# Prologue order of the degree statistics on the Vector engine, and the bias hand-over to GpSimd, in a four-stage graph residual-norm kernel

A Trainium2 kernel in raw Bass, reviewed for correctness before it was run.

## The reference

~~~python
import numpy as np
import jax
import jax.numpy as jnp
def _softmax(x, axis=-1):
    return jax.nn.softmax(x, axis=axis)
def _gelu(x):
    return jax.nn.gelu(x, approximate=True)
def _silu(x):
    return jax.nn.silu(x)
def _sigmoid(x):
    return jax.nn.sigmoid(x)
def _layernorm(x, axis=-1, eps=1e-05):
    m = jnp.mean(x, axis=axis, keepdims=True)
    v = jnp.var(x, axis=axis, keepdims=True)
    return (x - m) / jnp.sqrt(v + eps)
def _scatter_add(tgt, idx, src, axis=0):
    return tgt.at[idx].add(src)
def _segment_sum(src, seg, n):
    return jax.ops.segment_sum(src, seg, n)
kernel_name = 'mk_adj_resnorm_d4_adj_r2_fe28ea'
def setup_inputs(seed: int=0):
    np.random.seed(seed)
    _w = jnp.asarray
    def _rec_inputs():
        import jax
        import jax.numpy as jnp
        _gk = jax.random.key(seed)
        x = -0.0005207 + 1.001 * jax.random.normal(jax.random.fold_in(_gk, 1), (16, 512, 64), jnp.float32)
        _w = (1.0 + jnp.arange(512, dtype=jnp.float32)) ** (-0.5)
        _w = _w / _w.mean()
        _pij = jnp.clip(0.03125 * _w[:, None] * _w[None, :], 0.0, 1.0)
        _a = jax.random.uniform(jax.random.fold_in(_gk, 2), (16, 512, 512)) < _pij
        _a = jnp.logical_or(_a, jnp.eye(512, dtype=bool))
        _af = _a.astype(jnp.float32)
        _af = _af * jax.random.uniform(jax.random.fold_in(_gk, 3), (16, 512, 512), jnp.float32, 0.05, 1)
        adj = _af
        return (x, adj)
    x, adj = _rec_inputs()
    def _L0_gnn_setup():
        import jax, jax.numpy as jnp
        import numpy as np
        key = jax.random.key(seed)
        k1, k2 = jax.random.split(key)
        B, N, D = (8, 2048, 64)
        x = jax.random.normal(k1, (B, N, D), dtype=jnp.float32)
        A = jax.random.uniform(k2, (B, N, N), dtype=jnp.float32)
        return {'x': x, 'A': A}
    _L0_gnn_all = _L0_gnn_setup()
    _L0_gnn_in = {k: v for k, v in _L0_gnn_all.items() if k in ()}
    del _L0_gnn_all
    def _L1_gnn_setup():
        import jax, jax.numpy as jnp
        import numpy as np
        B, N, F_IN, F_OUT = (32, 1024, 64, 64)
        key = jax.random.key(seed)
        k1, k2, k3 = jax.random.split(key, 3)
        vertices = jax.random.normal(k1, (B, N, F_IN), dtype=jnp.float32)
        g_mat = jax.random.uniform(k2, (B, N, N), dtype=jnp.float32)
        W = jax.random.normal(k3, (F_OUT, F_IN), dtype=jnp.float32) * (1.0 / np.sqrt(F_IN))
        return {'vertices': vertices, 'g_mat': g_mat, 'W': W}
    _L1_gnn_all = _L1_gnn_setup()
    _L1_gnn_in = {k: v for k, v in _L1_gnn_all.items() if k in ('W',)}
    del _L1_gnn_all
    def _L2_gnn_setup():
        import jax, jax.numpy as jnp
        import numpy as np
        K_ORDERS = 4
        def _cheb_forward(inputs, graph, weight, bias):
            B, N, C = inputs.shape
            eye = jnp.eye(N, dtype=graph.dtype)
            d = jnp.sum(graph, axis=-1) ** (-0.5)
            L = eye[None] - d[:, :, None] * graph * d[:, None, :]
            polys = [jnp.broadcast_to(eye, (B, N, N)), L]
            for _ in range(2, K_ORDERS):
                polys.append(2.0 * jnp.matmul(L, polys[-1]) - polys[-2])
            mul_L = jnp.stack(polys[:K_ORDERS], axis=0)
            prop = jnp.einsum('kbnm,bmc->kbnc', mul_L, inputs)
            out = jnp.einsum('kbnc,kcd->bnd', prop, weight[:, 0])
            return out + bias
        key = jax.random.key(seed)
        k1, k2, k3 = jax.random.split(key, 3)
        B, N, C, D = (8, 512, 64, 64)
        inputs = jax.random.normal(k1, (B, N, C), dtype=jnp.float32)
        graph = jax.random.uniform(k2, (B, N, N), dtype=jnp.float32)
        weight = jax.random.normal(k3, (K_ORDERS, 1, C, D), dtype=jnp.float32) * (2.0 / (C + D)) ** 0.5
        bias = jnp.zeros((1, 1, D), dtype=jnp.float32)
        return {'inputs': inputs, 'graph': graph, 'weight': weight, 'bias': bias}
    _L2_gnn_all = _L2_gnn_setup()
    _L2_gnn_in = {k: v for k, v in _L2_gnn_all.items() if k in ('weight', 'bias')}
    del _L2_gnn_all
    def _L3_gnn_setup():
        import jax, jax.numpy as jnp
        import numpy as np
        B, L, F = (8, 2048, 64)
        key = jax.random.key(seed)
        k1, k2, k3, k4 = jax.random.split(key, 4)
        text = jax.random.normal(k1, (B, L, F), dtype=jnp.float32)
        adj = jax.random.uniform(k2, (B, L, L), dtype=jnp.float32)
        weight = jax.random.normal(k3, (F, F), dtype=jnp.float32) * (1.0 / np.sqrt(F))
        bias = jax.random.normal(k4, (F,), dtype=jnp.float32) * 0.01
        return {'text': text, 'adj': adj, 'weight': weight, 'bias': bias}
    _L3_gnn_all = _L3_gnn_setup()
    _L3_gnn_in = {k: v for k, v in _L3_gnn_all.items() if k in ('weight', 'bias')}
    del _L3_gnn_all
    return {'x': x, 'adj': adj, 'L1_gnn_W': _L1_gnn_in['W'], 'L2_gnn_weight': _L2_gnn_in['weight'], 'L2_gnn_bias': _L2_gnn_in['bias'], 'L3_gnn_weight': _L3_gnn_in['weight'], 'L3_gnn_bias': _L3_gnn_in['bias']}
def reference(x, adj, L1_gnn_W, L2_gnn_weight, L2_gnn_bias, L3_gnn_weight, L3_gnn_bias):
    import jax
    import jax.numpy as jnp
    def _L0_gnn_ref(x, A):
        import jax, jax.numpy as jnp
        import numpy as np
        deg = jnp.clip(jnp.sum(A, axis=2, keepdims=True), 1.0, None)
        A_norm = A / deg
        messages = jnp.matmul(A_norm, x)
        return messages
    def _L1_gnn_ref(vertices, g_mat, W):
        import jax, jax.numpy as jnp
        import numpy as np
        B, N, F_IN, F_OUT = (32, 1024, 64, 64)
        agg = jnp.einsum('bnm,bmf->bnf', g_mat, vertices)
        out = jnp.einsum('bnf,of->bno', agg, W)
        return out
    def _L2_gnn_ref(inputs, graph, weight, bias):
        import jax, jax.numpy as jnp
        import numpy as np
        K_ORDERS = 4
        def _cheb_forward(inputs, graph, weight, bias):
            B, N, C = inputs.shape
            eye = jnp.eye(N, dtype=graph.dtype)
            d = jnp.sum(graph, axis=-1) ** (-0.5)
            L = eye[None] - d[:, :, None] * graph * d[:, None, :]
            polys = [jnp.broadcast_to(eye, (B, N, N)), L]
            for _ in range(2, K_ORDERS):
                polys.append(2.0 * jnp.matmul(L, polys[-1]) - polys[-2])
            mul_L = jnp.stack(polys[:K_ORDERS], axis=0)
            prop = jnp.einsum('kbnm,bmc->kbnc', mul_L, inputs)
            out = jnp.einsum('kbnc,kcd->bnd', prop, weight[:, 0])
            return out + bias
        return _cheb_forward(inputs, graph, weight, bias)
    def _L3_gnn_ref(text, adj, weight, bias):
        import jax, jax.numpy as jnp
        import numpy as np
        B, L, F = (8, 2048, 64)
        hidden = jnp.einsum('blf,fo->blo', text, weight)
        out = jnp.einsum('bij,bjo->bio', adj, hidden)
        return out + bias
    x = _layernorm(x + _L0_gnn_ref(x, adj), axis=-1)
    x = _layernorm(x + _L1_gnn_ref(x, adj, L1_gnn_W), axis=-1)
    x = _layernorm(x + _L2_gnn_ref(x, adj, L2_gnn_weight, L2_gnn_bias), axis=-1)
    x = _layernorm(x + _L3_gnn_ref(x, adj, L3_gnn_weight, L3_gnn_bias), axis=-1)
    return x
_drawn_inputs = setup_inputs
def setup_inputs(seed=0):
    import zlib
    import numpy as np
    out = dict(_drawn_inputs(seed))
    spreads = {'L2_gnn_bias': (0.0, 0.1)}
    factors = {'L3_gnn_bias': 8.0}
    for name, (base, spread) in spreads.items():
        noise = np.random.default_rng([zlib.crc32(name.encode()), seed]).standard_normal(out[name].shape)
        drawn = base * np.exp(spread * noise) if base else spread * noise
        out[name] = jnp.asarray(drawn.astype(out[name].dtype))
    for name, factor in factors.items():
        out[name] = (out[name] * factor).astype(out[name].dtype)
    return out
~~~

## The kernel before

This version deadlocked:

~~~text
DeadlockException: Deadlock detected!
simulate(): machine quiescent with 54 timeline(s) still parked — deadlock:
  core 0 I-1703: parked on SemWait { wait: SyncWait { sync_type: semaphore, id: 126, ant_name: Some("y_done"), wait_mode: sem_ge_imm, wait_value: Some(1), wait_reg: None }, receive_overhead_ns: 8 }
  core 0 I-1705: parked on DeviceAcquire { device: Engine { engine: Activation, component: WAIT_STAGE }, role: OTHER, parts: DeviceParts { mask: 65535, mode: 0 } }
  core 0 I-1707: parked on DeviceAcquire { device: Engine { engine: Activation, component: WAIT_STAGE }, role: OTHER, parts: DeviceParts { mask: 65535, mode: 0 } }
  core 0 I-2509: parked on SemWait { wait: SyncWait { sync_type: semaphore, id: 118, ant_name: Some("rows_summed"), wait_mode: sem_ge_imm, wait_value: Some(12), wait_reg: None }, receive_overhead_ns: 7 }
  core 0 I-2510: parked on DeviceAcquire { device: Engine { engine: DVE, component: WAIT_STAGE }, role: OTHER, parts: DeviceParts { mask: 65535, mode: 0 } }
  core 0 I-2512: parked on DeviceAcquire { device: Engine { engine: DVE, component: WAIT_STAGE }, role: OTHER, parts: DeviceParts { mask: 65535, mode: 0 } }
  core 0 I-2514: parked on DeviceAcquire { device: Engine { engine: DVE, component: WAIT_STAGE }, role: OTHER, parts: DeviceParts { mask: 65535, mode: 0 } }
  core 0 I-341: parked on DeviceAcquire { device: Engine { engine: PE, component: WAIT_STAGE }, role: OTHER, parts: DeviceParts { mask: 65535, mode: 0 } }
[cut]
~~~

~~~python
import concourse.bass as bass
from concourse import mybir
from contextlib import ExitStack
F32 = mybir.dt.float32
F32R = mybir.dt.float32r
BF16 = mybir.dt.bfloat16
ALU = mybir.AluOpType
ACT = mybir.ActivationFunctionType
AX = mybir.AxisListType
SLOTS = 4
EPS = 1e-5
MEAN, LINEAR, CHEB0, XT, CHEB1, CHEB2, CONV = range(7)
STAGES = 7
NORMS = {MEAN: 0, LINEAR: 1, CHEB2: 2, CONV: 3}
OPERANDS = {MEAN: 0, LINEAR: 1, CHEB0: 2, CHEB1: 3, CHEB2: 4, CONV: 5}
FEEDS = {MEAN: LINEAR, LINEAR: CHEB0, CHEB0: CHEB1, CHEB1: CHEB2, CHEB2: CONV}
PARTS = {MEAN: 0, CHEB0: 1, CHEB1: 2, CHEB2: 3}
JOB_STAGES = (LINEAR, CHEB0, XT, CHEB1)
def resnorm_kernel(nc, x, adj, w1, w2, b2, w3, b3, out):
    graphs, nodes, feat = x.shape
    P = 128
    tiles = nodes // P
    jobs = SLOTS * tiles
    groups = graphs // SLOTS
    steps = STAGES * SLOTS
    wide = 2 * feat
    assert wide == P and graphs % SLOTS == 0
    a_view = adj.rearrange("b (t p) m -> b p t m", p=P)
    x_view = x.rearrange("b (t p) f -> b p t f", p=P)
    out_view = out.rearrange("b (t p) f -> b p t f", p=P)
    ctx = ExitStack()
    with ctx:
        def sb(name, shape, dt=F32):
            return ctx.enter_context(nc.sbuf_tensor(name, shape, dt))
        def sem(name):
            return ctx.enter_context(nc.semaphore(name))
        a_rows = [sb(f"a_rows{g}", [P, tiles, nodes]) for g in range(SLOTS)]
        at_hi = sb("at_hi", [P, 2, SLOTS, tiles, nodes], F32R)
        at_lo = sb("at_lo", [P, 2, SLOTS, tiles, nodes], F32R)
        centred = [sb(f"centred{g}", [P, tiles, feat]) for g in range(SLOTS)]
        xf = [sb(f"xf{g}", [P, tiles, feat]) for g in range(SLOTS)]
        xb = [sb(f"xb{g}", [P, tiles, feat]) for g in range(SLOTS)]
        x_over_d = [sb(f"x_over_d{g}", [P, tiles, feat]) for g in range(SLOTS)]
        dx = [sb(f"dx{g}", [P, tiles, feat]) for g in range(SLOTS)]
        operand = [sb(f"operand{g}", [P, tiles, wide], F32R) for g in range(SLOTS)]
        y = [sb(f"y{g}", [P, tiles, feat]) for g in range(SLOTS)]
        part = sb("part", [P, tiles, feat])
        square = sb("square", [P, tiles, feat])
        pt_sb = [sb(f"pt_sb{r}", [P, nodes]) for r in range(2)]
        summed = sb("summed", [P, nodes], BF16)
        cols = SLOTS * tiles
        rowsum = sb("rowsum", [P, cols])
        clipped = sb("clipped", [P, cols])
        inv_deg = sb("inv_deg", [P, cols])
        inv_sum = sb("inv_sum", [P, cols])
        d = sb("d", [P, cols])
        inv_d = sb("inv_d", [P, cols])
        feat_sum = sb("feat_sum", [P, cols])
        variance = sb("variance", [P, cols])
        var_eps = sb("var_eps", [P, cols])
        rstd = sb("rstd", [P, cols])
        minus_half = sb("minus_half", [P, cols])
        eps = sb("eps", [P, cols])
        ident = sb("ident", [P, P])
        fold_m = {s: sb(f"fold_m{s}", [P, wide]) for s in OPERANDS}
        fold_v0 = sb("fold_v0", [P, wide])
        w1_rows = sb("w1_rows", [feat, wide])
        w2_sb = sb("w2_sb", [P, 4, feat])
        b2_sb = sb("b2_sb", [P, 1, feat])
        b3_sb = sb("b3_sb", [P, 1, feat])
        w_sum = sb("w_sum", [P, 8])
        w_tmp = sb("w_tmp", [P, 2, feat])
        pt = [ctx.enter_context(nc.psum_tensor(f"pt{r}", [P, nodes], F32)) for r in range(2)]
        turned = [ctx.enter_context(nc.psum_tensor(f"turned{r}", [P, nodes], F32)) for r in range(2)]
        folded = [ctx.enter_context(nc.psum_tensor(f"folded{g}", [P, tiles, wide], F32))
                  for g in range(SLOTS)]
        a_loaded = [sem(f"a_loaded{g}") for g in range(SLOTS)]
        x_loaded = [sem(f"x_loaded{g}") for g in range(SLOTS)]
        xf_free = [sem(f"xf_free{g}") for g in range(SLOTS)]
        weights_loaded = sem("weights_loaded")
        turned_done = sem("turned_done")
        product_done = sem("product_done")
        fold_done = sem("fold_done")
        w1_turned = sem("w1_turned")
        at_hi_done = sem("at_hi_done")
        rows_summed = sem("rows_summed")
        pt_copied = sem("pt_copied")
        squared = sem("squared")
        hi_done = sem("hi_done")
        at_lo_done = sem("at_lo_done")
        feat_summed = sem("feat_summed")
        centred_done = sem("centred_done")
        part_done = sem("part_done")
        y_done = sem("y_done")
        cheb_done = sem("cheb_done")
        variance_done = sem("variance_done")
        norm_done = sem("norm_done")
        dx_done = sem("dx_done")
        lo_done = sem("lo_done")
        clip_done = sem("clip_done")
        stats_done = sem("stats_done")
        eyes_done = sem("eyes_done")
        setup_done = sem("setup_done")
        ident_started = sem("ident_started")
        ident_done = sem("ident_done")
        var_done = sem("var_done")
        rstd_done = sem("rstd_done")
        biased_done = sem("biased_done")
        over_d_done = sem("over_d_done")
        d_done = sem("d_done")
        inv_d_done = sem("inv_d_done")
        def step_count(i, s, g):
            return i * steps + s * SLOTS + g + 1
        def norm_count(i, s, g):
            return i * (len(NORMS) * SLOTS) + NORMS[s] * SLOTS + g + 1
        def operand_count(i, s, g):
            return i * (len(OPERANDS) * SLOTS) + OPERANDS[s] * SLOTS + g + 1
        def part_count(i, s, g):
            return i * (len(PARTS) * SLOTS) + PARTS[s] * SLOTS + g + 1
        def cheb_count(i, s, g):
            return i * (2 * SLOTS) + (s == CHEB1) * SLOTS + g + 1
        def biased_count(i, s, g):
            return i * (2 * SLOTS) + (s == CHEB2) * SLOTS + g + 1
        def slot_count(i, g):
            return i * SLOTS + g + 1
        def job_count(i, job):
            return i * jobs + job + 1
        def cols_of(t, g):
            return t[:, g * tiles:(g + 1) * tiles]
        def by_row(t, g):
            return cols_of(t, g).unsqueeze(2).broadcast_to([P, tiles, feat])
        def steps_of(i, last_group):
            own = [(i, s, g) for s in range(LINEAR, STAGES) for g in range(SLOTS)]
            return own if last_group else own + [(i + 1, MEAN, g) for g in range(SLOTS)]
        def job_at(s, g, last_group):
            if last_group or s not in JOB_STAGES:
                return None
            return JOB_STAGES.index(s) * SLOTS + g
        EYES = (MEAN, CHEB0, CHEB1, CHEB2)
        SETUP_STEPS = 21
        block = ctx.enter_context(nc.Block())
        @block.sync
        def _(sp):
            def load_a(p, g):
                sp.dma_start(a_rows[g][:, :, :], a_view[p * SLOTS + g]).then_inc(a_loaded[g], 16)
            def load_x(p, g):
                sp.dma_start(centred[g][:, :, :], x_view[p * SLOTS + g]).then_inc(x_loaded[g], 16)
            def reload_a(p):
                for g in range(SLOTS):
                    sp.wait_ge(turned_done, job_count(p - 1, g * tiles + tiles - 1))
                    sp.wait_ge(rows_summed, job_count(p - 1, g * tiles + tiles - 1))
                    load_a(p, g)
            def reload_x(p):
                for g in range(SLOTS):
                    sp.wait_ge(y_done, norm_count(p - 1, MEAN, g))
                    load_x(p, g)
            def store(i):
                for g in range(SLOTS):
                    sp.wait_ge(norm_done, norm_count(i, CONV, g))
                    sp.dma_start(out_view[i * SLOTS + g], xf[g][:, :, :]).then_inc(xf_free[g], 16)
            for g in range(SLOTS):
                load_a(0, g)
                load_x(0, g)
            reload_a(1)
            with sp.Fori(0, groups - 2) as i:
                reload_x(i + 1)
                reload_a(i + 2)
                store(i)
            reload_x(groups - 1)
            store(groups - 2)
            store(groups - 1)
            for g in range(SLOTS):
                sp.wait_ge(xf_free[g], 16 * groups + 16)
        @block.tensor
        def _(pe):
            def turn(p, job):
                g, c = job // tiles, job % tiles
                if c == 0:
                    pe.wait_ge(a_loaded[g], 16 * p + 16)
                if not isinstance(p, int) or job >= 2:
                    pe.wait_ge(at_lo_done, job_count(p, job) - 2)
                for t in range(tiles):
                    last = nc.tensor.transpose(turned[job % 2][:, t * P:(t + 1) * P],
                                               a_rows[g][:, t, c * P:(c + 1) * P], ident[:, :])
                last.then_inc(turned_done, 1)
            def product(i, s, g):
                r = g % 2
                if not isinstance(i, int) or s != MEAN or g >= 2:
                    pe.wait_ge(pt_copied, step_count(i, s, g) - 2)
                if s == XT:
                    pe.wait_ge(over_d_done, slot_count(i, g))
                    for u in range(tiles // 2):
                        last = nc.tensor.transpose(pt[r][:, u * P:(u + 1) * P],
                                                   x_over_d[g][:, 2 * u:2 * u + 2, :], ident[:, :])
                    last.then_inc(product_done, 1)
                    return
                if s == MEAN:
                    pe.wait_ge(at_lo_done, job_count(i, g * tiles + tiles - 1))
                pe.wait_ge(lo_done, operand_count(i, s, g))
                for c in range(tiles):
                    for a in (at_hi, at_lo):
                        last = nc.tensor.matmul(pt[r][:, :], operand[g][:, c, :], a[:, i % 2, g, c, :],
                                                start=(c == 0 and a is at_hi),
                                                stop=(c == tiles - 1 and a is at_lo))
                last.then_inc(product_done, 1)
            def fold(i, s, g):
                r = g % 2
                pe.wait_ge(pt_copied, step_count(i, s, g))
                if (s, g) == (LINEAR, 0):
                    pe.wait_ge(setup_done, SETUP_STEPS)
                if s == XT:
                    pe.wait_ge(part_done, part_count(i, CHEB0, g))
                    for u in range(tiles // 2):
                        last = nc.tensor.matmul(folded[g][:, 2 * u:2 * u + 2, feat:wide],
                                                pt_sb[r][:, u * P:(u + 1) * P], fold_v0[:, :],
                                                start=False, stop=False, skip_group_check=True)
                    last.then_inc(fold_done, 1)
                    return
                for t in range(tiles):
                    last = nc.tensor.matmul(folded[g][:, t, :], pt_sb[r][:, t * P:(t + 1) * P],
                                            fold_m[s][:, :],
                                            start=(t == 0 and s not in (CHEB1, CHEB2)),
                                            stop=(t == tiles - 1), skip_group_check=True)
                last.then_inc(fold_done, 1)
            def turn_slot(g):
                for c in range(tiles):
                    turn(0, g * tiles + c)
            pe.wait_ge(ident_done, 1)
            turn_slot(0)
            turn_slot(1)
            product(0, MEAN, 0)
            turn_slot(2)
            pe.wait_ge(eyes_done, len(EYES))
            fold(0, MEAN, 0)
            product(0, MEAN, 1)
            turn_slot(3)
            fold(0, MEAN, 1)
            product(0, MEAN, 2)
            pe.wait_ge(weights_loaded, 16 * 8)
            pe.wait_ge(at_lo_done, jobs)
            nc.tensor.transpose(turned[0][:, 0:feat], w1_rows[:, :], ident[0:feat, 0:feat]).then_inc(w1_turned, 1)
            fold(0, MEAN, 2)
            product(0, MEAN, 3)
            def group(i, last_group):
                before = (i, MEAN, SLOTS - 1)
                for step in steps_of(i, last_group):
                    product(*step)
                    job = job_at(*step[1:], last_group)
                    if job is not None:
                        turn(i + 1, job)
                    fold(*before)
                    before = step
                if last_group:
                    fold(*before)
            with pe.Fori(0, groups - 1) as i:
                group(i, False)
            group(groups - 1, True)
        @block.scalar
        def _(act):
            act.dma_start(w1_rows[:, 0:feat], w1).then_inc(weights_loaded, 16)
            act.dma_start(w1_rows[:, feat:wide], w1).then_inc(weights_loaded, 16)
            for half in (0, feat):
                act.dma_start(w2_sb[half:half + feat, :, :],
                              w2.rearrange("k o c d -> c (k o) d")).then_inc(weights_loaded, 16)
                act.dma_start(fold_m[CONV][half:half + feat, 0:feat], w3).then_inc(weights_loaded, 16)
            act.dma_start(b2_sb[:, 0, :], b2[0, 0, :].partition_broadcast(P)).then_inc(weights_loaded, 16)
            act.dma_start(b3_sb[:, 0, :], b3.partition_broadcast(P)).then_inc(weights_loaded, 16)
            def turned_hi(p, job):
                g, c = job // tiles, job % tiles
                act.wait_ge(turned_done, job_count(p, job))
                nc.scalar.activation(at_hi[:, p % 2, g, c, :], turned[job % 2][:, :],
                                     ACT.Copy).then_inc(at_hi_done, 1)
            def sum_rows(p, job):
                g, t = job // tiles, job % tiles
                if t == 0:
                    act.wait_ge(a_loaded[g], 16 * p + 16)
                if g == 0 and t == 0 and not isinstance(p, int):
                    act.wait_ge(stats_done, p * SLOTS)
                    act.wait_ge(inv_d_done, p * SLOTS)
                if not (isinstance(p, int) and p == 0 and job == 0):
                    act.wait_ge(rows_summed, job_count(p, job) - 1)
                nc.scalar.activation(summed[:, :], a_rows[g][:, t, :], ACT.Copy,
                                     accum_out=rowsum[:, job:job + 1]).then_inc(rows_summed, 1)
            def copy_pt(i, s, g):
                r = g % 2
                act.wait_ge(product_done, step_count(i, s, g))
                if not isinstance(i, int) or s != MEAN or g >= 2:
                    act.wait_ge(fold_done, step_count(i, s, g) - 2)
                n = nodes if s != XT else tiles // 2 * P
                nc.scalar.activation(pt_sb[r][:, 0:n], pt[r][:, 0:n], ACT.Copy).then_inc(pt_copied, 1)
            def square_y(i, s, g):
                act.wait_ge(y_done, norm_count(i, s, g))
                nc.scalar.activation(square[:, :, :], y[g][:, :, :], ACT.Square,
                                     scale=feat ** -0.5).then_inc(squared, 1)
            def hi_first(p, g):
                act.wait_ge(centred_done, slot_count(p, g))
                if not isinstance(p, int):
                    act.wait_ge(product_done, step_count(p - 1, CONV, g))
                nc.scalar.activation(operand[g][:, :, 0:feat], centred[g][:, :, :],
                                     ACT.Copy).then_inc(hi_done, 1)
            def hi(i, s, g):
                if s == LINEAR:
                    act.wait_ge(dx_done, slot_count(i, g))
                    src = dx[g]
                elif s in (CHEB0, CHEB1):
                    act.wait_ge(cheb_done, cheb_count(i, s, g))
                    src = xf[g]
                else:
                    act.wait_ge(norm_done, norm_count(i, s, g))
                    src = xf[g]
                act.wait_ge(product_done, step_count(i, s, g))
                nc.scalar.activation(operand[g][:, :, 0:feat], src[:, :, :], ACT.Copy).then_inc(hi_done, 1)
            def hi_slot(g):
                hi_first(0, g)
                for c in range(tiles):
                    turned_hi(0, g * tiles + c)
            def sum_slot(g):
                for t in range(tiles):
                    sum_rows(0, g * tiles + t)
            hi_slot(0)
            sum_slot(0)
            hi_slot(1)
            copy_pt(0, MEAN, 0)
            sum_slot(1)
            hi_slot(2)
            square_y(0, MEAN, 0)
            copy_pt(0, MEAN, 1)
            sum_slot(2)
            hi_slot(3)
            square_y(0, MEAN, 1)
            hi(0, MEAN, 0)
            copy_pt(0, MEAN, 2)
            sum_slot(3)
            square_y(0, MEAN, 2)
            hi(0, MEAN, 1)
            copy_pt(0, MEAN, 3)
            square_y(0, MEAN, 3)
            hi(0, MEAN, 2)
            def group(i, last_group):
                steps_now = steps_of(i, last_group)
                def incoming(n):
                    copy_pt(*steps_now[n])
                    job = job_at(*steps_now[n][1:], last_group)
                    if job is not None:
                        turned_hi(i + 1, job)
                incoming(0)
                incoming(1)
                before = (i, MEAN, SLOTS - 1)
                for n, step in enumerate(steps_now):
                    _, s, g = step
                    if s in NORMS:
                        square_y(*step)
                    if before[1] in FEEDS:
                        hi(*before)
                    if s == CONV and not last_group:
                        hi_first(i + 1, g)
                    job = job_at(s, g, last_group)
                    if job is not None:
                        sum_rows(i + 1, job)
                    if n + 2 < len(steps_now):
                        incoming(n + 2)
                    before = step
            with act.Fori(0, groups - 1) as i:
                group(i, False)
            group(groups - 1, True)
        @block.vector
        def _(dve):
            count = [0]
            def setup(ins):
                count[0] += 1
                ins.then_inc(setup_done, 1)
                dve.wait_ge(setup_done, count[0])
            def sum_feat(p, g):
                dve.wait_ge(x_loaded[g], 16 * p + 16)
                nc.vector.tensor_reduce(cols_of(feat_sum, g), centred[g][:, :, :], AX.X, ALU.add)\
                    .then_inc(feat_summed, 1)
            def centre(p, g):
                dve.wait_ge(feat_summed, slot_count(p, g))
                nc.vector.scalar_tensor_tensor(centred[g][:, :, :], by_row(feat_sum, g), -1.0 / feat,
                                               centred[g][:, :, :], ALU.mult, ALU.add)\
                    .then_inc(centred_done, 1)
            def lo_first(p, g):
                dve.wait_ge(hi_done, operand_count(p, MEAN, g))
                nc.vector.tensor_tensor(operand[g][:, :, feat:wide], centred[g][:, :, :],
                                        operand[g][:, :, 0:feat].bitcast(F32), ALU.subtract)\
                    .then_inc(lo_done, 1)
            def turned_lo(p, job):
                g, c = job // tiles, job % tiles
                dve.wait_ge(at_hi_done, job_count(p, job))
                nc.vector.tensor_tensor(at_lo[:, p % 2, g, c, :], turned[job % 2][:, :],
                                        at_hi[:, p % 2, g, c, :].bitcast(F32), ALU.subtract)\
                    .then_inc(at_lo_done, 1)
            def invert(p, g):
                dve.wait_ge(rows_summed, job_count(p, g * tiles + tiles - 1))
                nc.vector.tensor_scalar(cols_of(clipped, g), cols_of(rowsum, g), 1.0, None, ALU.max)\
                    .then_inc(clip_done, 1)
                nc.vector.reciprocal(cols_of(inv_sum, g), cols_of(rowsum, g))
                dve.wait_ge(clip_done, slot_count(p, g))
                nc.vector.reciprocal(cols_of(inv_deg, g), cols_of(clipped, g)).then_inc(stats_done, 1)
            def read_fold(i, s, g):
                own = folded[g][:, :, 0:feat]
                if (s, g) == (CHEB2, 0):
                    dve.wait_ge(cheb_done, cheb_count(i, CHEB1, SLOTS - 1))
                elif s == CHEB1 or s == CHEB0 and g > 0:
                    dve.wait_ge(cheb_done, cheb_count(i, s, g) - 1)
                elif s in (MEAN, CHEB2) and g > 0:
                    dve.wait_ge(y_done, norm_count(i, s, g) - 1)
                dve.wait_ge(fold_done, step_count(i, s, g))
                if s == MEAN:
                    dve.wait_ge(stats_done, slot_count(i, g))
                    nc.vector.tensor_tensor(part[:, :, :], own, by_row(inv_deg, g), ALU.mult)\
                        .then_inc(part_done, 1)
                    residual = centred[g]
                elif s in (CHEB0, CHEB1):
                    factor = -1.0 if s == CHEB0 else -2.0
                    nc.vector.scalar_tensor_tensor(part[:, :, :], own, factor, by_row(inv_sum, g),
                                                   ALU.mult, ALU.mult).then_inc(part_done, 1)
                    dve.wait_ge(part_done, part_count(i, s, g))
                    if s == CHEB0:
                        dve.wait_ge(biased_done, biased_count(i, LINEAR, g))
                        dve.wait_ge(over_d_done, slot_count(i, g))
                    nc.vector.tensor_tensor(xf[g][:, :, :], part[:, :, :], dx[g][:, :, :], ALU.add)\
                        .then_inc(cheb_done, 1)
                    return
                elif s == CHEB2:
                    nc.vector.scalar_tensor_tensor(part[:, :, :], folded[g][:, :, feat:wide], -1.0,
                                                   by_row(d, g), ALU.mult, ALU.mult).then_inc(part_done, 1)
                    residual = xb[g]
                elif s == LINEAR:
                    residual = xf[g]
                else:
                    dve.wait_ge(biased_done, biased_count(i, CHEB2, g))
                    residual = xb[g]
                if s in (MEAN, CHEB2):
                    dve.wait_ge(part_done, part_count(i, s, g))
                    own = part[:, :, :]
                nc.vector.tensor_tensor(y[g][:, :, :], own, residual[:, :, :], ALU.add)\
                    .then_inc(y_done, 1)
            def sum_squares(i, s, g):
                dve.wait_ge(squared, norm_count(i, s, g))
                nc.vector.tensor_reduce(cols_of(variance, g), square[:, :, :], AX.X, ALU.add)\
                    .then_inc(variance_done, 1)
            def normalise(i, s, g):
                dve.wait_ge(rstd_done, norm_count(i, s, g))
                if s == MEAN:
                    dve.wait_ge(xf_free[g], 16 * i + 16)
                nc.vector.tensor_tensor(xf[g][:, :, :], y[g][:, :, :], by_row(rstd, g), ALU.mult)\
                    .then_inc(norm_done, 1)
                if s == LINEAR:
                    dve.wait_ge(norm_done, norm_count(i, s, g))
                    dve.wait_ge(d_done, slot_count(i, g))
                    nc.vector.tensor_tensor(dx[g][:, :, :], xf[g][:, :, :], by_row(d, g), ALU.mult)\
                        .then_inc(dx_done, 1)
            def lo(i, s, g):
                dve.wait_ge(hi_done, operand_count(i, FEEDS[s], g))
                src = dx[g] if s == LINEAR else xf[g]
                nc.vector.tensor_tensor(operand[g][:, :, feat:wide], src[:, :, :],
                                        operand[g][:, :, 0:feat].bitcast(F32), ALU.subtract)\
                    .then_inc(lo_done, 1)
            for g in range(SLOTS):
                nc.vector.memset(xf[g][:, 0, 0:1], 0.0).then_inc(xf_free[g], 16)
            setup(nc.vector.memset(minus_half[:, :], -0.5))
            setup(nc.vector.memset(eps[:, :], EPS))
            for s in (MEAN, LINEAR, CONV):
                setup(nc.vector.memset(fold_m[s][:, feat:wide], 0.0))
            setup(nc.vector.memset(fold_v0[:, :], 0.0))
            dve.wait_ge(ident_done, 1)
            for s in EYES:
                nc.vector.tensor_tensor(fold_m[s][:, 0:feat], ident[:, 0:feat], ident[:, feat:wide],
                                        ALU.add).then_inc(eyes_done, 1)
            def take_slot(g):
                sum_feat(0, g)
                centre(0, g)
                lo_first(0, g)
                for c in range(tiles):
                    turned_lo(0, g * tiles + c)
                invert(0, g)
            take_slot(0)
            take_slot(1)
            take_slot(2)
            read_fold(0, MEAN, 0)
            sum_squares(0, MEAN, 0)
            take_slot(3)
            read_fold(0, MEAN, 1)
            normalise(0, MEAN, 0)
            sum_squares(0, MEAN, 1)
            lo(0, MEAN, 0)
            read_fold(0, MEAN, 2)
            normalise(0, MEAN, 1)
            sum_squares(0, MEAN, 2)
            lo(0, MEAN, 1)
            dve.wait_ge(weights_loaded, 16 * 8)
            dve.wait_ge(w1_turned, 1)
            w1_t = fold_m[LINEAR][:, 0:feat]
            w3_c = fold_m[CONV][:, 0:feat]
            setup(nc.vector.tensor_copy(w1_t, turned[0][:, 0:feat]))
            nc.vector.tensor_reduce(w_sum[:, 0:4], w2_sb[:, :, :], AX.X, ALU.add)
            nc.vector.tensor_reduce(w_sum[:, 4:5], w1_t, AX.X, ALU.add)
            nc.vector.tensor_reduce(w_sum[:, 5:6], w3_c, AX.X, ALU.add)
            nc.vector.tensor_reduce(w_sum[:, 6:7], b2_sb[:, 0, :], AX.X, ALU.add)
            setup(nc.vector.tensor_reduce(w_sum[:, 7:8], b3_sb[:, 0, :], AX.X, ALU.add))
            setup(nc.vector.scalar_tensor_tensor(w2_sb[:, :, :], w_sum[:, 0:4].unsqueeze(2).broadcast_to([P, 4, feat]),
                                                 -1.0 / feat, w2_sb[:, :, :], ALU.mult, ALU.add))
            for n, w in enumerate((w1_t, w3_c, b2_sb[:, 0, :], b3_sb[:, 0, :])):
                setup(nc.vector.scalar_tensor_tensor(w, w_sum[:, 4 + n:5 + n].broadcast_to([P, feat]),
                                                     -1.0 / feat, w, ALU.mult, ALU.add))
            w_k = [w2_sb[:, k, :] for k in range(4)]
            v1, v2, v3 = (fold_m[s][:, feat:wide] for s in (CHEB0, CHEB1, CHEB2))
            setup(nc.vector.tensor_scalar(v3, w_k[3], 2.0, None, ALU.mult))
            setup(nc.vector.scalar_tensor_tensor(v2, w_k[3], 2.0, w_k[2], ALU.mult, ALU.add))
            setup(nc.vector.tensor_scalar(v2, v2, 2.0, None, ALU.mult))
            setup(nc.vector.scalar_tensor_tensor(w_tmp[:, 0, :], w_k[3], 3.0, w_k[1], ALU.mult, ALU.add))
            setup(nc.vector.scalar_tensor_tensor(v1, w_k[2], 2.0, w_tmp[:, 0, :], ALU.mult, ALU.add))
            setup(nc.vector.tensor_tensor(w_tmp[:, 0, :], w_k[0], w_k[1], ALU.add))
            setup(nc.vector.tensor_tensor(w_tmp[:, 1, :], w_k[2], w_k[3], ALU.add))
            for h in range(2):
                rows = slice(h * feat, (h + 1) * feat)
                ins = nc.vector.scalar_tensor_tensor(fold_v0[rows, rows], w_tmp[rows, 0, :], -1.0,
                                                     w_tmp[rows, 1, :], ALU.mult, ALU.subtract)
            setup(ins)
            assert count[0] == SETUP_STEPS, count[0]
            read_fold(0, MEAN, 3)
            normalise(0, MEAN, 2)
            sum_squares(0, MEAN, 3)
            lo(0, MEAN, 2)
            def group(i, last_group):
                steps_now = steps_of(i, last_group)
                def split_job(n):
                    if n < len(steps_now):
                        job = job_at(*steps_now[n][1:], last_group)
                        if job is not None:
                            turned_lo(i + 1, job)
                split_job(0)
                before = (i, MEAN, SLOTS - 1)
                for n, step in enumerate(steps_now):
                    _, s, g = step
                    if s != XT:
                        read_fold(*step)
                    if before[1] in NORMS:
                        normalise(*before)
                    if s in NORMS:
                        sum_squares(*step)
                    if before[1] in FEEDS:
                        lo(*before)
                    if before[1] == CONV and not last_group:
                        lo_first(i + 1, before[2])
                    split_job(n + 1)
                    if s == CHEB2 and not last_group:
                        sum_feat(i + 1, g)
                        centre(i + 1, g)
                    if s == CONV and not last_group:
                        invert(i + 1, g)
                    before = step
                if last_group:
                    normalise(*before)
            with dve.Fori(0, groups - 1) as i:
                group(i, False)
            group(groups - 1, True)
        @block.gpsimd
        def _(pool):
            nc.gpsimd.memset(ident[:, :], 0.0).then_inc(ident_started, 1)
            pool.wait_ge(ident_started, 1)
            nc.gpsimd.affine_select(out=ident[:, :], in_=ident[:, :], compare_op=ALU.not_equal, fill=1.0,
                                    base=0, pattern=[[-1, P]], channel_multiplier=1).then_inc(ident_done, 1)
            def root(p, g):
                pool.wait_ge(rows_summed, job_count(p, g * tiles + tiles - 1))
                if not isinstance(p, int):
                    pool.wait_ge(part_done, part_count(p - 1, CHEB2, g))
                nc.gpsimd.tensor_tensor(cols_of(d, g), cols_of(rowsum, g), cols_of(minus_half, g),
                                        ALU.pow).then_inc(d_done, 1)
                pool.wait_ge(d_done, slot_count(p, g))
                nc.gpsimd.tensor_tensor(cols_of(inv_d, g), cols_of(rowsum, g), cols_of(d, g),
                                        ALU.mult).then_inc(inv_d_done, 1)
            def root_var(i, s, g):
                pool.wait_ge(variance_done, norm_count(i, s, g))
                nc.gpsimd.tensor_tensor(cols_of(var_eps, g), cols_of(variance, g), cols_of(eps, g),
                                        ALU.add).then_inc(var_done, 1)
                pool.wait_ge(var_done, norm_count(i, s, g))
                nc.gpsimd.tensor_tensor(cols_of(rstd, g), cols_of(var_eps, g), cols_of(minus_half, g),
                                        ALU.pow).then_inc(rstd_done, 1)
            def add_bias(i, s, g):
                bias = b2_sb if s == LINEAR else b3_sb
                pool.wait_ge(norm_done, norm_count(i, s, g))
                nc.gpsimd.tensor_tensor(xb[g][:, :, :], xf[g][:, :, :], bias[:, :, :].broadcast_to([P, tiles, feat]),
                                        ALU.add).then_inc(biased_done, 1)
            def over_d(i, g):
                pool.wait_ge(norm_done, norm_count(i, LINEAR, g))
                pool.wait_ge(inv_d_done, slot_count(i, g))
                nc.gpsimd.tensor_tensor(x_over_d[g][:, :, :], xf[g][:, :, :], by_row(inv_d, g), ALU.mult)\
                    .then_inc(over_d_done, 1)
            pool.wait_ge(setup_done, 2)
            root(0, 0)
            root(0, 1)
            root_var(0, MEAN, 0)
            root(0, 2)
            root_var(0, MEAN, 1)
            root_var(0, MEAN, 2)
            root(0, 3)
            root_var(0, MEAN, 3)
            def group(i, last_group):
                before = (i, MEAN, SLOTS - 1)
                for step in steps_of(i, last_group):
                    _, s, g = step
                    if before[1] == LINEAR:
                        over_d(i, before[2])
                    if before[1] in (LINEAR, CHEB2):
                        add_bias(*before)
                    if s in NORMS:
                        root_var(*step)
                    if s == CONV and not last_group:
                        root(i + 1, g)
                    before = step
            with pool.Fori(0, groups - 1) as i:
                group(i, False)
            group(groups - 1, True)
_INS = ['x', 'adj', 'L1_gnn_W', 'L2_gnn_weight', 'L2_gnn_bias', 'L3_gnn_weight', 'L3_gnn_bias']
_OUTS = [((16, 512, 64), 'float32')]
def kernel(**inputs):
    import numpy as _np
    import concourse.bacc as _bacc
    from concourse import mybir as _mybir
    from concourse.bass_utils import run_bass_kernel_spmd as _run
    nc = _bacc.Bacc("TRN2", target_bir_lowering=False, num_devices=1)
    arrays, args = {}, []
    for name in _INS:
        a = _np.ascontiguousarray(inputs[name])
        arrays[f"in_{name}_dram"] = a
        args.append(nc.dram_tensor(f"in_{name}_dram", a.shape, _mybir.dt.from_np(a.dtype), kind="ExternalInput").ap())
    for i, (shape, dtype) in enumerate(_OUTS):
        dt = _mybir.dt.from_np(_np.dtype(dtype))
        args.append(nc.dram_tensor(f"out_{i}_dram", shape, dt, kind="ExternalOutput").ap())
    resnorm_kernel(nc, *args)
    r = _run(nc, [arrays], core_ids=[0])
    got = tuple(r.results[0][f"out_{i}_dram"] for i in range(len(_OUTS)))
    return got[0]
~~~

## The change

The kernel runs four residual graph layers with layernorm over 16 graphs, four slots at a time. The next group's adjacency transposes and splits are overlapped with the current group's products. The change takes `invert` out of `take_slot` and places each `invert(0, g)` after the Scalar engine has been able to sum that slot's rows, so that the prologue can drain. It also makes GpSimd wait for the finished weight setup before it reads the centred biases.

~~~diff
--- before.py
+++ after.py
@@ -473,23 +473,26 @@
                 centre(0, g)
                 lo_first(0, g)
                 for c in range(tiles):
                     turned_lo(0, g * tiles + c)
-                invert(0, g)
             take_slot(0)
             take_slot(1)
+            invert(0, 0)
             take_slot(2)
+            invert(0, 1)
             read_fold(0, MEAN, 0)
             sum_squares(0, MEAN, 0)
             take_slot(3)
+            invert(0, 2)
             read_fold(0, MEAN, 1)
             normalise(0, MEAN, 0)
             sum_squares(0, MEAN, 1)
             lo(0, MEAN, 0)
             read_fold(0, MEAN, 2)
             normalise(0, MEAN, 1)
             sum_squares(0, MEAN, 2)
             lo(0, MEAN, 1)
+            invert(0, 3)
             dve.wait_ge(weights_loaded, 16 * 8)
             dve.wait_ge(w1_turned, 1)
             w1_t = fold_m[LINEAR][:, 0:feat]
             w3_c = fold_m[CONV][:, 0:feat]
@@ -579,8 +582,10 @@
                 nc.gpsimd.tensor_tensor(cols_of(rstd, g), cols_of(var_eps, g), cols_of(minus_half, g),
                                         ALU.pow).then_inc(rstd_done, 1)
             def add_bias(i, s, g):
                 bias = b2_sb if s == LINEAR else b3_sb
+                if (s, g) == (LINEAR, 0):
+                    pool.wait_ge(setup_done, SETUP_STEPS)
                 pool.wait_ge(norm_done, norm_count(i, s, g))
                 nc.gpsimd.tensor_tensor(xb[g][:, :, :], xf[g][:, :, :], bias[:, :, :].broadcast_to([P, tiles, feat]),
                                         ALU.add).then_inc(biased_done, 1)
             def over_d(i, g):
~~~

## The check

The check is the build for the chip, then a run in the instruction-level simulator with its race detector on. The run must end, and the outputs must be finite and agree with the reference within bounds. The ways it can end:

A. it passes
B. a data race: two accesses to the same memory (SBUF, PSUM or DRAM) that nothing orders, a PSUM bank conflict among them
C. a semaphore race: a wait that different increments can meet, or an increment or clear that is not ordered with a wait and can change what the wait sees
D. deadlock or hang: instructions wait on each other for ever, whether the build finds the cycle, the simulator stops, or the run times out
E. NaN or inf turns up in an output or on the way
F. wrong values: finite, but they differ from the reference by more than the check allows
G. a read of memory that was never written or still holds another tile's data, or an access out of bounds
H. the build refuses the kernel: no space, an operand or instruction that the hardware rules do not allow, or a check of the builder such as low-precision accumulation
I. the chip stops the program with an error

## The review, before the run

Constants: tiles 4, jobs 16, groups 4, steps 28.

**Prologue deadlock, the subject of the change.** The old `invert(0, 2)` waited for `rows_summed` 12. `sum_slot(2)` sat behind `square_y(0, MEAN, 0)`, which needed a `read_fold` that came after that invert.
- Now `invert(0, 0)` needs 4 and `invert(0, 1)` needs 8. Both sums precede `hi_slot(2)`.
- `invert(0, 2)` needs 12, and `sum_slot(2)` precedes `hi_slot(3)`.
- `invert(0, 3)` needs 16, and `sum_slot(3)` precedes `square_y(0, MEAN, 2)`, whose result `sum_squares(0, MEAN, 2)` has already consumed.
- Each `read_fold(0, MEAN, g)` still finds `stats_done` at g+1.
- GpSimd `root` and `root_var` interleave without a cycle.

**Steady loop.** `fold(n)` follows `product(n+1)` and `turn(n+1)`. The latter needs `at_lo_done` of step n-1's job, which `split_job` issued at step n-2. `lo_done` for step n+1 comes at step n-2 at the latest. No cycle found. The final `xf_free` wait is 80 = 16 + 4·16.

**Bias tiles.** DVE centres `b2_sb` and `b3_sb` in place. `pool.wait_ge(setup_done, SETUP_STEPS)` now orders GpSimd's reads after that. Count: 6 early setups, then 1+1+1+4+3+1+2+1+1 = 15, total 21. Safe.

**Other buffers checked.**
- `pt` and `pt_sb` are guarded by counts minus 2.
- `at_hi`/`at_lo` parity is ordered through PE order and `turned_done`.
- `a_rows` reloads wait for both readers.
- `centred` reloads wait for the MEAN `y_done`.
- `square` and `part` reuse is ordered by `y_done` and `cheb_done`.
- The eight PSUM tensors fill eight banks. The old version already built, so space and operand rules look fine.

**Least trusted place: `turned[0]` as the landing place of w1.** PE waits `at_lo_done` ≥ 16, then issues `nc.tensor.transpose(turned[0][:, 0:feat], w1_rows[:, :], ...)`. DVE reads it with `setup(nc.vector.tensor_copy(w1_t, turned[0][:, 0:feat]))`. That copy comes after `lo(0, MEAN, 1)` and `invert(0, 3)`.

The next PE writer of `turned[0]` is `turn(1, 0)`, right after `product(0, LINEAR, 0)` in the first loop trip. Everything PE waits on between the w1 transpose and that write:
- `fold(0, MEAN, 2)`: `pt_copied` ≥ 3.
- `product(0, MEAN, 3)`: `pt_copied` ≥ 2, `at_lo_done` ≥ 16, `lo_done` ≥ 4.
- `product(0, LINEAR, 0)`: `pt_copied` ≥ 3, `lo_done` ≥ 5. Four `lo_first` plus `lo(0, MEAN, 0)` give 5, and all precede the w1 copy.
- `turn(1, 0)`: `a_loaded[0]` ≥ 32, and `at_lo_done` ≥ `job_count(1, 0) - 2` = 15, already met before the w1 transpose. The slot-0 reload behind `a_loaded` depends only on `turned_done` ≥ 4 and `rows_summed` ≥ 4.

None of these follows the DVE copy. The job accounting in `at_lo_done` does not include the extra w1 use of the bank. PE's only setup wait is inside `fold` at `(s, g) == (LINEAR, 0)`, after both `turn(1, 0)` and `turn(1, 1)`.

The timing is also bad. Once `fold(0, MEAN, 2)` finishes, PE can run straight through to `turn(1, 0)`. DVE must first do `read_fold(0, MEAN, 2)`, a normalise, a sum of squares that waits on the Scalar engine, another `lo`, and `invert(0, 3)`. The overwrite probably lands first, so w1 would be replaced by adjacency values.

The PSUM page of the Trainium skill says the chip does not arbitrate between a TensorE write and a VectorE read in one bank and quadrant, and asks for a semaphore per bank. Here the only edge is PE to DVE (`w1_turned`); the edge back is missing.

The repair is to make PE wait for the copy before the first `turn(1, 0)`, for example `setup_done` ≥ 7.

**Numerics.** The hi/lo split of both operands, fp32 folds and centred weights look adequate. `start` on `t == 0` clears the whole bank, and CHEB1/CHEB2 accumulate on purpose.

Chances: A 8%, B 82%, C 2%, D 3%, E 1%, F 3%, G 0.5%, H 0.4%, I 0.1%.

Forecast: B

## The result

The version failed with a data race.

~~~text
PsumBankConflict: PSUM bank conflict (core 0): DVE READ(turned0) and the earlier PE WRITE(turned0) both use PSUM bank 2, partitions 0-31, and nothing orders them: the earlier instruction is PE instruction #121 and engine DVE is only synchronized with PE instructions through #101. Two engines may not access one 2048-byte PSUM bank within the same 32-partition quadrant at the same time, reads included and whether or not their bytes overlap (here partitions 0-127 on PE and 0-127 on DVE): the bank is one single-ported RAM per partition and the hardware does not arbitrate. On trn2 the NEFF runs to completion and NRT reports TRAINIUM_NC_ERROR_TYPE_PSUM_COLLISION (NRT_EXEC_COMPLETED_WITH_ERR, code 1004), a colliding read can return corrupted data and a colliding Activation or DVE write is mostly dropped; measured for every pairing of a PE write, an Activation read or write and a DVE read or write in one block, clean across quadrants and across banks. Order the two with a semaphore wait, or put them on different banks. (neuron-cc's scheduler fences such pairs, in a pass concourse does not run; Tile serializes the accesses to each PSUM bank.)
Prior Instruction I-455 :  PE Matmult out=[dt.float32@turned0_set+384:[[512, 128], [1, 128]]] in=[dt.float32@ident_set:[[128, 128], [1, 128]], dt.float32@a_rows0_set+1536:[[2048, 128], [1, 128]]] start_tensor_calc=True stop_tensor_calc=True is_transpose=True tile_size=(128, 128) tile_position=(0, 0)  update:S[turned_done]++1
Current Instruction I-2567 : DVE TensorCopy wait:S[w1_turned]>=1 out=[dt.float32@fold_m1_set:[[128, 128], [1, 64]]] in=[dt.float32@turned0_set:[[512, 128], [1, 64]]]  update:S[setup_done]++1
~~~

## The repair

A later version passed the same check. Against the failing version:

~~~diff
--- before.py
+++ after.py
@@ -99,6 +99,7 @@
         lo_done = sem("lo_done")
         clip_done = sem("clip_done")
         stats_done = sem("stats_done")
+        w1_copied = sem("w1_copied")
         eyes_done = sem("eyes_done")
         setup_done = sem("setup_done")
         ident_started = sem("ident_started")
@@ -137,7 +138,7 @@
                 return None
             return JOB_STAGES.index(s) * SLOTS + g
         EYES = (MEAN, CHEB0, CHEB1, CHEB2)
-        SETUP_STEPS = 21
+        SETUP_STEPS = 20
         block = ctx.enter_context(nc.Block())
         @block.sync
         def _(sp):
@@ -241,6 +242,7 @@
             nc.tensor.transpose(turned[0][:, 0:feat], w1_rows[:, :], ident[0:feat, 0:feat]).then_inc(w1_turned, 1)
             fold(0, MEAN, 2)
             product(0, MEAN, 3)
+            pe.wait_ge(w1_copied, 1)
             def group(i, last_group):
                 before = (i, MEAN, SLOTS - 1)
                 for step in steps_of(i, last_group):
@@ -487,16 +489,17 @@
             normalise(0, MEAN, 0)
             sum_squares(0, MEAN, 1)
             lo(0, MEAN, 0)
+            w1_t = fold_m[LINEAR][:, 0:feat]
+            dve.wait_ge(w1_turned, 1)
+            nc.vector.tensor_copy(w1_t, turned[0][:, 0:feat]).then_inc(w1_copied, 1)
             read_fold(0, MEAN, 2)
             normalise(0, MEAN, 1)
             sum_squares(0, MEAN, 2)
             lo(0, MEAN, 1)
             invert(0, 3)
             dve.wait_ge(weights_loaded, 16 * 8)
-            dve.wait_ge(w1_turned, 1)
-            w1_t = fold_m[LINEAR][:, 0:feat]
+            dve.wait_ge(w1_copied, 1)
             w3_c = fold_m[CONV][:, 0:feat]
-            setup(nc.vector.tensor_copy(w1_t, turned[0][:, 0:feat]))
             nc.vector.tensor_reduce(w_sum[:, 0:4], w2_sb[:, :, :], AX.X, ALU.add)
             nc.vector.tensor_reduce(w_sum[:, 4:5], w1_t, AX.X, ALU.add)
             nc.vector.tensor_reduce(w_sum[:, 5:6], w3_c, AX.X, ALU.add)
~~~

## Which parts matter

Each of these was run through the same check:

- only the part of the repair at lines 102 to 102 (from `eyes_done = sem("eyes_done")`) of the failing version: failed with a data race, as before
- only the part of the repair at lines 140 to 140 (from `SETUP_STEPS = 21`) of the failing version: was refused by the build ("AssertionError: 21 /   line 637, in kernel: resnorm_kernel(nc, *args) /   line 366, in resnorm_kernel: @block.vector")
- the repair without its part at lines 140 to 140 (from `SETUP_STEPS = 21`) of the failing version: was refused by the build ("AssertionError: 20 /   line 640, in kernel: resnorm_kernel(nc, *args) /   line 368, in resnorm_kernel: @block.vector")
- the repair without its part at lines 244 to 244 (from `def group(i, last_group):`) of the failing version: failed with a data race ("PsumBankConflict: PSUM bank conflict (core 0): PE WRITE(turned0) and the earlier DVE READ(turned0) both use PSUM bank 2, partitions 0-31, and nothing orders them: the earlier instruction is DVE instruction #60 and engine PE is only synchronized with DVE instructions through #59. Two engines may not access one 2048-byte PSUM bank within the same 32-partition quadrant at the same time, reads included and whether or not their bytes overlap (here partitions 0-127 on DVE and 0-127 on PE): the bank is one single-ported RAM per partition and the hardware does n")
- the repair without its part at lines 496 to 499 (from `dve.wait_ge(w1_turned, 1)`) of the failing version: was refused by the build ("AssertionError: 21 /   line 642, in kernel: resnorm_kernel(nc, *args) /   line 368, in resnorm_kernel: @block.vector")

## Why

**The fault.** `turned[0]` is one of two PSUM banks that carry the adjacency transposes, and it is borrowed once for w1. PE writes it with `nc.tensor.transpose(turned[0][:, 0:feat], w1_rows[:, :], ...)`. DVE reads it with `setup(nc.vector.tensor_copy(w1_t, turned[0][:, 0:feat]))`. `w1_turned` orders that write before that read. No line makes PE's next write to the bank wait for the read.

**The next write.** It is `turn(1, 0)` in the first trip of PE's loop, right after `product(0, LINEAR, 0)`. Its guard is `at_lo_done` ≥ `job_count(1, 0) - 2` = 15, and PE had already waited for 16 before the w1 transpose. `product(0, LINEAR, 0)` waits for `lo_done` ≥ 5, which `lo(0, MEAN, 0)` supplies well before the copy. `a_loaded[0]` ≥ 32 depends on loads and their own guards, not on the copy.

**The tool's numbers.** Counting PE transposes and matmuls in code order:
- slots 0 and 1 turned: 32; `product(0, MEAN, 0)`: 40; slot 2: 56
- `fold` of MEAN 0: 60; product 1: 68; slot 3: 84
- fold 1: 88; product 2: 96; the w1 transpose: 97
- fold 2: 101; product 3: 109
- `product(0, LINEAR, 0)`: 117; `turn(1, 0)`: 121

So #121 is the last transpose of `turn(1, 0)`, which agrees with the printed operand at `a_rows0_set+1536`. DVE's knowledge stops at #101, the end of `fold(0, MEAN, 2)`, learned through the `fold_done` wait in `read_fold(0, MEAN, 2)`. In this run PE's write came before DVE's read, so the bytes of w1 had already been overwritten by the t=0 transpose of that turn.

**What the change did.** None of the lines at fault were touched by it. The earlier version deadlocked. Here DVE reached the copy, which stands after all four `invert` calls, so their new places let the prologue get that far.

**What cures it.** `pe.wait_ge(w1_copied, 1)` before PE's group loop, together with `.then_inc(w1_copied, 1)` on the copy, adds the missing edge from reader to next writer. It is a real ordering and does not merely silence the check. The repair without that wait still raced, in the other direction: PE's write came against the earlier DVE instruction #60, with PE synchronized only through #59. Counted the same way, DVE #59 is `lo(0, MEAN, 0)` and #60 is the moved copy. Moving the copy earlier changes which side comes first but does not order the two.

**The other lines.** The new semaphore is only a name; declared alone it left the race as before. `SETUP_STEPS = 20` is bookkeeping, because the copy no longer goes through `setup`. Changed alone it was refused with 21, and left out it was refused with 20. `dve.wait_ge(w1_copied, 1)` on DVE replaces the wait that `setup` gave before DVE reads `w1_t` again.

**What is not settled.** The run without the part at lines 496 to 499 stopped at the count assertion, so it says nothing about the race. No run shows whether the copy had to move. By reading it did not: nothing DVE does up to the old place of the copy needs PE to enter the loop. A smaller repair would be `pe.wait_ge(setup_done, 7)` before the loop, the copy being the seventh setup step (not run). The wait of GpSimd on `SETUP_STEPS` in `add_bias` stays in the version that passed, but no run isolates it.

## On a chip

Yes, it can do harm. The Trainium skill's PSUM page says a TensorE write and a VectorE read of one bank and quadrant at once raise an error, are not arbitrated, and can return wrong data. By the code, even without a collision in time, a write that lands first makes DVE copy adjacency values in place of w1.

## The review in hindsight

The review named the fault, the letter and both instructions. The deciding step was to list every wait PE passes between the w1 transpose and `turn(1, 0)`, and to put numbers on them: "already met before the w1 transpose" for `at_lo_done` ≥ 15, and `lo_done` ≥ 5 met by instructions that precede the copy. It drew the right conclusion, "the edge back is missing", and its guess that the overwrite would land first matches the reported order.

Its suggested wait on `setup_done` ≥ 7 differs from the repair that passed, which uses a semaphore of its own, and was not run. No step of the review is contradicted by the runs.

## What to carry to other kernels

When a PSUM bank in a rotation is borrowed for a one-off use, check that the rotation's own reuse guard, or a separate wait of the next writer, covers the borrower's read; here a guard of 15 was already met before the borrowed write was issued. List every wait the next writer passes and ask whether any can only be met after the read. Moving the read earlier is no substitute for the wait where no wait that the next writer passes covers the moved read, as the repair without PE's wait showed. After a deadlock is cleared, review the code behind it as if new, since it may never have been reached.
